# A change to a kernel

A Trainium2 kernel in raw Bass. Each change is traced through the code before it is run; then its result is given, and at the end why.

## The inputs

From the reference program:

~~~python
kernel_name = 'mk_gnn_preln_d4_gnn_r8_5c631a'
~~~

The reference program's inputs, by name, type and shape:

~~~text
x: float32 [12500, 64]
src: int32 [200000]
dst: int32 [200000]
edge_attr_64: float32 [200000, 64]
edge_weight: float32 [200000]
edge_weight_n2: float32 [200000]
L0_gnn_msg_W1: float32 [192, 64]
L0_gnn_msg_b1: float32 [64]
L0_gnn_msg_W2: float32 [64, 64]
L0_gnn_msg_b2: float32 [64]
L0_gnn_upd_W1: float32 [128, 64]
L0_gnn_upd_b1: float32 [64]
L0_gnn_upd_W2: float32 [64, 64]
L0_gnn_upd_b2: float32 [64]
L1_gnn_W: float32 [64, 64]
L1_gnn_b: float32 [64]
L1_gnn_deg_coeff: float32 [2]
L1_gnn_coeff_param: float32 [3]
L1_gnn_scale_param: float32 [1]
L2_gnn_W1_l: float32 [64, 64]
L2_gnn_b1_l: float32 [64]
L2_gnn_W1_r: float32 [64, 64]
L2_gnn_W2_l: float32 [64, 64]
L2_gnn_b2_l: float32 [64]
L2_gnn_W2_r: float32 [64, 64]
L3_gnn_attn_w: float32 [128, 1]
L3_gnn_lin_w: float32 [64, 128]
L3_gnn_lin_b: float32 [64]
~~~

## The kernel

This version passes the check below. Parts that the changes do not touch are left out, as marked.

~~~python
from contextlib import ExitStack
import concourse.bass as bass
from concourse import mybir
P = 128
D = 64
TPC = 8
CE = P * TPC
U = 4
GT = 10
NEG = -1.0e30
BIG = 1.0e30
TOP = 96
SB = 256
TG = 30
GE = P * TG
KF = 5
# ... lines 17 to 26 left out
        self.sem, self.before = sem, 0
    def at(self, g):
        return self.before + g + 1
def gnn_kernel(nc, a, out):
# ... lines 31 to 34 left out
    NPAD = NT * P
# ... lines 36 to 40 left out
    NGR = -(-E // GE)
    NSB = -(-N // SB)
    TWICE_G = NGR * GE - E
    assert NGR % 2 and NSB % 2 and NSB // 2 == 24 and E >= GE
    with ExitStack() as ctx:
        def sb(name, shape, dt=F32):
            return ctx.enter_context(nc.sbuf_tensor(name, shape, dt))
        def sem(name):
            return ctx.enter_context(nc.semaphore(name))
# ... lines 50 to 64 left out
        X = sb("X", [P, NT, D])
# ... lines 66 to 85 left out
        before_j = sb("before_j", [TG, TG], BF16)
# ... lines 87 to 107 left out
        ps = ctx.enter_context(nc.psum_tensor("ps", [P, 8, 512], F32))
# ... lines 109 to 126 left out
        with nc.Block() as block:
# ... lines 128 to 161 left out
            def _(pool):
                pool.memset(ident[:], 0.0).then_inc(s_i, 1)
                pool.memset(lower[:], 1.0).then_inc(s_i, 1)
                pool.iota(iota_f[:], [[1, P]], base=0, channel_multiplier=0, allow_small_or_imprecise_dtypes=True).then_inc(s_i, 1)
                pool.iota(trash[:], [[1, 1]], base=N, channel_multiplier=1, allow_small_or_imprecise_dtypes=True).then_inc(s_i, 1)
                pool.wait_ge(s_i, 4)
                pool.affine_select(out=ident[:], in_=ident[:], compare_op=ALU.not_equal, fill=1.0, base=0,
                                   pattern=[[-1, P]], channel_multiplier=1).then_inc(s_i, 1)
                pool.affine_select(out=lower[:], in_=lower[:], compare_op=ALU.is_gt, fill=0.0, base=0,
# ... lines 171 to 173 left out
                pool.memset(before_j[:], 1.0).then_inc(s_i, 1)
                pool.memset(ones30[:], 1.0).then_inc(s_i, 1)
                pool.iota(iota256[:], [[1, SB]], base=1, channel_multiplier=0, allow_small_or_imprecise_dtypes=True).then_inc(s_i, 1)
                pool.iota(iota_p1[:], [[P, 2]], base=1, channel_multiplier=1, allow_small_or_imprecise_dtypes=True).then_inc(s_i, 1)
                pool.wait_ge(s_i, 12)
                pool.affine_select(out=upper[:], in_=upper[:], compare_op=ALU.is_gt, fill=0.0, base=0,
                                   pattern=[[1, P]], channel_multiplier=-1).then_inc(s_i, 1)
                pool.affine_select(out=before_j[:], in_=before_j[:], compare_op=ALU.is_gt, fill=0.0, base=0,
# ... lines 182 to 212 left out
        def tiles_of(b, n, lo, hi):
            return ps[:, b, 0:n * SPAN].rearrange("p (t m) -> p t m", m=SPAN)[:, :, lo:hi]
# ... lines 215 to 229 left out
        def phase(name, take, plan, rows):
            with ExitStack() as scratch:
                used = []
                def pair(n, shape):
                    return [scratch.enter_context(nc.sbuf_tensor(f"{name}_{n}{k}", shape, F32)) for k in range(2)]
# ... lines 235 to 243 left out
                def done(ins, step):
                    if step not in steps:
                        steps[step] = Step(sem("node_" + step))
                    if step not in used:
                        used.append(step)
                    ins.then_inc(steps[step].sem, 1)
                def after(eng, step, g, back=0):
                    if step not in steps:
                        steps[step] = Step(sem("node_" + step))
                    if not (isinstance(g, int) and g < back):
                        eng.wait_ge(steps[step].sem, steps[step].at(g - back))
                def rows_left(eng, k, s, turn):
                    if not (isinstance(turn, int) and turn < 2):
                        eng.wait_ge(out_sem[k][s], outs[k] + (turn - 1) * 16)
                def store(k):
                    table, buf, cols, step, _ = rows[k]
                    def f(sp, g, s, turn):
                        after(sp, step, g)
                        hold(sp)
                        with nc.allow_non_contiguous_dma("a column of scores"):
                            sp.dma_start(node_rows(table, g), group_of(T, g) if buf == "T" else src_of[buf][s][:, :, 0:cols]).then_inc(out_sem[k][s], 16)
# ... lines 265 to 280 left out
                def v_mean(dve, g, s, turn):
                    after(dve, "mean", g)
                    for b, t0, n in parts:
                        ins = dve.tensor_tensor(tN[s][:, t0:t0 + n, :], tiles_of(FIRST + b, n, 0, D),
                                                each(rdeg[:, bass.ds(g * GT + t0, n)], n), ALU.mult)
# ... lines 286 to 289 left out
                    if take == "sage1":
                        after(dve, "hi", g, 2)
# ... lines 292 to 296 left out
                def v_soft(dve, g, s, turn):
# ... lines 298 to 304 left out
                    for b, t0, n in parts:
                        ins = dve.tensor_tensor(tN[s][:, t0:t0 + n, :], tiles_of(FIRST + b, n, 0, D), each(st[s][:, 1, t0:t0 + n], n), ALU.mult)
# ... lines 307 to 311 left out
                def v_xc(dve, g, s, turn):
# ... lines 313 to 317 left out
                    done(dve.tensor_scalar(st[s][:, 1, :], st[s][:, 0, :], 1.0 / D, None, ALU.mult), "avg")
# ... lines 319 to 323 left out
                def v_h(dve, g, s, turn):
# ... lines 325 to 327 left out
                    done(dve.scalar_tensor_tensor(hN[s][:, :, 0:D], xc[s][:], 0.0, each(st[s][:, 4, :]), ALU.max, ALU.mult), "h")
# ... lines 329 to 333 left out
                def v_rest(dve, g, s, turn):
                    after(dve, "hi", g)
# ... lines 336 to 354 left out
                def v_wh(dve, g, s, turn):
# ... lines 356 to 362 left out
                    dve.scalar_tensor_tensor(group_of(X, g), rN[s][:, :, 0:D], coef[:, 12:13], group_of(X, g), ALU.mult, ALU.add)
# ... lines 364 to 386 left out
                def a_hi(act, g, s, turn):
                    after(act, "row" if take == "msg" else "h", g)
                    hold(act)
                    done(act.activation(piece(g, 0), whole(s), ACT.Copy), "hi")
# ... lines 391 to 446 left out
                def p_own(pe, g, s, turn):
                    after(pe, "hT", g)
                    if take == "msg":
                        after(pe, "pre", g, -2 if not isinstance(g, int) or g + 2 < NG else -(NG - 1 - g))
# ... lines 451 to 465 left out
                def groups(eng, plan):
                    def iteration(i, k, hi):
                        for lag, f in plan:
                            s = k - lag
                            if s < hi and not (isinstance(i, int) and i * 2 + s < 0):
# ... lines 471 to 476 left out
                    for k in range(2, 2 + max(lag for lag, _ in plan)):
# ... lines 478 to 481 left out
                def _(sp):
                    if sync_plan:
                        groups(sp, sync_plan)
# ... lines 485 to 488 left out
                def _(dve):
# ... lines 490 to 492 left out
                    groups(dve, [(lag, made["v_" + f]) for lag, f in plan["v"]])
                ones[0] += total_ones[0]
                @block.scalar
                def _(act):
                    if plan["a"]:
                        groups(act, [(lag, made["a_" + f]) for lag, f in plan["a"]])
                @block.tensor
                def _(pe):
                    if ones[0]:
                        pe.wait_ge(s_ones, ones[0])
                    groups(pe, [(lag, made["p_" + f]) for lag, f in plan["p"]])
# ... lines 504 to 539 left out
        def edge_pass(name, stages, src_table, cols, bufs, programs, rows_user, oh_user="sums", win_user="pre",
                      last_stage="acc", win_table=None, wcols=0, edges=False, oht=F32):
            with ExitStack() as scope:
                S = {n: scope.enter_context(nc.semaphore(f"{name}_{n}")) for n in stages.split()}
                loaded = [scope.enter_context(nc.semaphore(f"{name}_loaded{k}")) for k in range(2)]
                def buf(n, shape, dt=F32, k=2):
                    return [scope.enter_context(nc.sbuf_tensor(f"{name}_{n}{i}", shape, dt)) for i in range(k)]
# ... lines 547 to 565 left out
                with nc.Fori(0, rounds) as r:
                    def at(c, back=0):
                        return c + (1 + U - back)
                    def chunks(eng, *stages):
                        def iteration(i, k, lo, hi):
                            for lag, body in stages:
                                s = k - lag
                                if lo <= s < hi:
                                    body((i * U) + s, s % U, i + (s // U + 1), isinstance(i, int) and i * U + s == C - 1)
# ... lines 575 to 579 left out
                        for k in range(U + max(lag for lag, _ in stages)):
# ... lines 581 to 586 left out
                    def run(eng, key):
                        chunks(eng, *[(lag, lambda c, h, turn, last, f=f: f(K, eng, c, h, turn)) for lag, f in programs[key]])
# ... lines 589 to 597 left out
                    with nc.Block() as block:
                        if load_inc:
                            @block.sync
                            def _(sp):
                                def body(c, h, turn, last):
                                    b = h % 2
                                    if win_table is not None:
                                        first = sp.value_load(base_i[0:1, bass.ds(c, 1)], min_val=0, max_val=N)
                                        sp.wait_ge(S[win_user], at(c, 2))
                                        hold(sp)
                                        with nc.allow_non_contiguous_dma("a window's column"):
                                            sp.dma_start(B["win"][b][:], win_table[bass.ds(first, P), 0:wcols]).then_inc(loaded[b], 16)
                                    if edges:
                                        sp.wait_ge(S["edge_turned"], at(c, 2))
                                        hold(sp)
                                        lo = E - CE if last else c * CE
                                        rows = a["edge_attr_64"][bass.ds(lo, CE), :].rearrange("(p j) d -> p j d", j=TPC)
                                        sp.dma_start(B["edge"][b][:], rows).then_inc(loaded[b], 16)
                                chunks(sp, (0, body))
# ... lines 617 to 684 left out
        def msg_dve_split(K, dve, c, h, turn):
            S, B, at, b = K["S"], K["B"], K["at"], h % 2
            hi, mid, lo = (B["winp"][b][:, k * D:(k + 1) * D] for k in range(3))
            K["wait_loads"](dve, h, turn)
            dve.wait_ge(S["pre"], at(c, 2))
            dve.tensor_copy(hi, B["win"][b][:]).then_inc(S["wp_hi"], 1)
            dve.wait_ge(S["wp_hi"], at(c))
            dve.tensor_tensor(B["wrest"][b][:], B["win"][b][:], hi, ALU.subtract).then_inc(S["wp_rest"], 1)
# ... lines 693 to 741 left out
        def group_setup():
            with ExitStack() as scope:
                def buf(n, shape, dt=F32):
                    return scope.enter_context(nc.sbuf_tensor("g_" + n, shape, dt))
# ... lines 746 to 749 left out
                hi = buf("hi", [P, NGR])
                in_, made, cut, turned, saved, plus, weighed = (scope.enter_context(nc.semaphore("g_" + n))
                                                          for n in ("in", "made", "cut", "turned", "saved", "plus", "weighed"))
                with nc.Block() as block:
# ... lines 754 to 764 left out
                    def _(pool):
                        pool.wait_ge(made, 4)
                        for t, fill in ((blk, -1.0), (dst, float(N))):
                            pool.affine_select(out=t[:, NGR - 1, :], in_=t[:, NGR - 1, :], compare_op=ALU.is_gt, fill=fill,
                                               base=1 - TWICE_G, pattern=[[1, TG]], channel_multiplier=TG).then_inc(cut, 1)
                    @block.vector
                    def _(dve):
                        dve.wait_ge(in_, 128)
                        dve.tensor_scalar(ew2[:], ew2[:], coef[:, 0:1], coef[:, 1:2], ALU.mult, ALU.add)
                        dve.drain()
                        dve.scalar_tensor_tensor(soft_p[:], ew2[:], -1.0, ew2[:], ALU.mult, ALU.min).then_inc(plus, 1)
# ... lines 776 to 778 left out
                        dve.tensor_scalar(part[:], src[:], 1.0 / SB, 0.5 / SB - 0.5, ALU.mult, ALU.add).then_inc(made, 1)
# ... lines 780 to 782 left out
                        dve.scalar_tensor_tensor(part[:], blk[:], -float(SB), src[:], ALU.mult, ALU.add)
                        dve.tensor_copy(recs[:, :, 0, :], blk[:]).then_inc(made, 1)
                        dve.drain()
                        dve.tensor_scalar(recs[:, :, 1, :], part[:], 1.0, None, ALU.add).then_inc(made, 1)
                        dve.wait_ge(made, 6)
                        dve.tensor_reduce(lo_hi[:, 0, :], dst[:], AX, ALU.min)
                        dve.tensor_reduce(lo_hi[:, 1, :], dst[:], AX, ALU.max).then_inc(made, 1)
                        dve.tensor_tensor(part[:], src[:], dst[:], ALU.not_equal)
                        dve.wait_ge(plus, 3)
                        dve.scalar_tensor_tensor(ew2[:], ew2[:], 0.0, soft_p[:], ALU.max, ALU.add)
                        dve.drain()
                        dve.tensor_tensor(ew[:], ew[:], ew2[:], ALU.mult)
                        dve.drain()
                        dve.tensor_tensor(ew[:], ew[:], part[:], ALU.mult).then_inc(weighed, 1)
                        dve.wait_ge(weighed, 1)
                        dve.tensor_copy(recs[:, :, 2, :], ew[:]).then_inc(weighed, 1)
                        dve.drain()
                        dve.tensor_tensor(ew[:], ew[:], recs[:, :, 2, :], ALU.subtract)
                        dve.drain()
                        dve.tensor_copy(recs[:, :, 3, :], ew[:]).then_inc(weighed, 1)
                        dve.drain()
                        dve.tensor_tensor(recs[:, :, 4, :], ew[:], recs[:, :, 3, :], ALU.subtract).then_inc(weighed, 1)
                        dve.wait_ge(turned, 1)
                        dve.tensor_reduce(ends[:, 0:1], ps[0:NGR, 0, 0:P], AX, ALU.min)
                        dve.tensor_reduce(ends[:, 1:2], ps[0:NGR, 1, 0:P], AX, ALU.max).then_inc(made, 1)
                        dve.wait_ge(turned, 2)
                        dve.tensor_copy(gbase0[:], ps[:, 2, 0:NGR])
                        dve.tensor_copy(gbase[:], ps[:, 2, 0:NGR])
                        dve.tensor_copy(hi[:], ps[:, 3, 0:NGR])
                        dve.tensor_scalar(lim[:], iota_f[:, 0:NT // 2], float(SB), None, ALU.mult)
                        dve.drain()
                        dve.tensor_copy(gbase_i[:], gbase[0:1, :])
                        dve.tensor_tensor(hi[:], hi[:], gbase0[:], ALU.subtract)
                        dve.drain()
                        dve.tensor_reduce(gstate[:, 0:1], hi[:], AX, ALU.max)
                        dve.drain()
                        dve.tensor_scalar(lim[:], lim[:], gstate[:, 0:1], None, ALU.is_le)
                        dve.drain()
                        dve.tensor_reduce(gstate[:, 1:2], lim[:], AX, ALU.add)
                        dve.drain()
                    @block.scalar
                    def _(act):
                        act.wait_ge(plus, 1)
                        act.activation(soft_p[:], soft_p[:], ACT.Exp).then_inc(plus, 1)
                        act.wait_ge(plus, 2)
                        act.activation(soft_p[:], soft_p[:], ACT.Ln, bias=small[:, 1:2]).then_inc(plus, 1)
                    @block.tensor
                    def _(pe):
                        pe.wait_ge(made, 7)
                        for k in range(2):
                            ins = pe.transpose(ps[0:NGR, k, 0:P], lo_hi[:, k, :], ident[:])
                        ins.then_inc(turned, 1)
                        pe.wait_ge(made, 8)
                        for k in range(2):
                            ins = pe.matmul(ps[:, 2 + k, 0:NGR], bc(ends[:, k:k + 1], [NGR, P]), ident[0:NGR, 0:NGR], start=True, stop=True)
                        ins.then_inc(turned, 1)
                with nc.Block() as block:
                    @block.sync
                    def _(sp):
                        for s in (in_, made, cut, turned, saved, plus, weighed):
                            sp.sem_clear(s)
        def need(eng, sem, value):
            if not (isinstance(value, int) and value <= 0):
                eng.wait_ge(sem, value)
        def build_slots(name, groups, depth, final):
            with ExitStack() as scope:
                S = {n: scope.enter_context(nc.semaphore(f"{name}_{n}")) for n in
                     "iota oh fields tot tots carry cnt most prod rank dlo off inside late slot ohslot routed base ids turned rows".split()}
                loaded = [scope.enter_context(nc.semaphore(f"{name}_loaded{k}")) for k in range(depth)]
                left = [scope.enter_context(nc.semaphore(f"{name}_left{k}")) for k in range(depth)]
                def buf(n, shape, dt=F32, k=depth):
                    return [scope.enter_context(nc.sbuf_tensor(f"{name}_{n}{i}", shape, dt)) for i in range(k)]
                iota_s, iota_slot = buf("iota_s", [P, NSB, TG], BF16, 1)[0], buf("iota_slot", [P, P, TG], BF16, 1)[0]
                recb, recf = buf("recb", [P, KF, TG], BF16), buf("recf", [P, TG])
                oh, carry, totS = buf("oh", [P, NSB, TG], BF16), buf("carry", [TG, NSB, TG], BF16), buf("totS", [TG, NSB], BF16)
                prod, t = buf("prod", [P, NSB, TG]), buf("t", [P, 4, TG])
                dlo, slot = buf("dlo", [P, TG], BF16), buf("slot", [P, TG], BF16)
                fields, ohslot = buf("fields", [P, KF, NSB, TG], BF16), buf("ohslot", [P, P, TG], BF16)
                cols, ids, rows = buf("cols", [P, 3, NSB]), buf("ids", [P, 2 * NSB], BF16), buf("rows", [2 * NSB, P], BF16)
                flat = lambda v: v.rearrange("p s j -> p (s j)")
                over_j = lambda v, n: v.rearrange("p (s o) -> p s o", o=1).broadcast_to([v.shape[0], n, TG])
                over_s = lambda v, n: v.rearrange("p (o j) -> p o j", o=1).broadcast_to([v.shape[0], n, TG])
# ... lines 865 to 901 stand in the diff
                    sp.dma_start(pair_rows[:, 1, bass.ds(g * P, P)], rows[b][NSB:2 * NSB, :]).then_inc(left[b], 16)
                    sp.dma_start(dcol[bass.ds(g, 1)].rearrange("o p n -> p (o n)"), cols[b][:, 1, :]).then_inc(left[b], 16)
                    sp.dma_start(scol[:, bass.ds(g * NSB, NSB)], cols[b][:, 0, :]).then_inc(left[b], 16)
                    sp.dma_start(bcol[:, bass.ds(g * NSB, NSB)], cols[b][:, 2, :]).then_inc(left[b], 16)
                def dve_body(dve, g, b, turn):
                    dve.wait_ge(S["cnt"], at(g, depth))
                    dve.wait_ge(loaded[b], (turn + 1) * 32)
                    dve.tensor_tensor(oh[b][:], iota_s[:], over_s(recb[b][:, 0, :], NSB), ALU.is_equal).then_inc(S["oh"], 1)
                    dve.tensor_scalar(dlo[b][:], recf[b][:], gbase[:, bass.ds(g, 1)], -1.0, ALU.subtract, ALU.subtract).then_inc(S["dlo"], 1)
                    dve.tensor_scalar(t[b][:, 0, :], recf[b][:], gbase[:, bass.ds(g, 1)], SB / 2 - 0.5, ALU.subtract, ALU.subtract).then_inc(S["off"], 1)
                    dve.wait_ge(S["routed"], at(g, depth))
                    dve.wait_ge(S["oh"], at(g))
# ... lines 914 to 924 stand in the diff
                    dve.tensor_tensor(flat(prod[b][:]).rearrange("p (k n) -> p k n", n=NB), ps[:, 1:4, 0:NB], flat(oh[b][:]).rearrange("p (k n) -> p k n", n=NB),
                                      ALU.mult).then_inc(S["prod"], 1)
                    dve.tensor_tensor(cmax[:], cmax[:], ps[:, 7, 256:256 + NSB], ALU.max).then_inc(S["most"], 1)
                    dve.wait_ge(S["prod"], at(g))
                    dve.tensor_reduce(t[b][:, 2, :], prod[b][:].rearrange("p s j -> p j s"), AX, ALU.add).then_inc(S["rank"], 1)
                    dve.wait_ge(S["rank"], at(g))
                    dve.tensor_scalar(t[b][:, 3, :], t[b][:, 2, :], gstate[:, 2:3], -1.0, ALU.subtract, ALU.subtract).then_inc(S["late"], 1)
                    dve.wait_ge(S["late"], at(g))
                    dve.wait_ge(S["inside"], at(g))
                    dve.scalar_tensor_tensor(slot[b][:], t[b][:, 1, :], float(SB // 2) ** 2, t[b][:, 3, :], ALU.is_lt, ALU.mult).then_inc(S["slot"], 1)
                    dve.wait_ge(S["slot"], at(g))
                    dve.tensor_tensor(ohslot[b][:], iota_slot[:], over_s(slot[b][:], P), ALU.is_equal).then_inc(S["ohslot"], 1)
                def dve_weight(dve, g, b, turn):
                    dve.wait_ge(S["routed"], at(g))
                    dve.wait_ge(left[b], turn * 96 + 96)
                    dve.tensor_reduce(cols[b][:, 2, :], ps[:, 4 + b, 2 * NSB:5 * NSB].rearrange("p (k s) -> p s k", s=NSB), AX, ALU.add).then_inc(S["base"], 1)
                def act_body(act, g, b, turn):
                    act.wait_ge(S["tot"], at(g))
                    act.wait_ge(S["carry"], at(g, depth))
                    act.activation(totS[b][:], ps[0:TG, 0, 0:NSB], ACT.Copy).then_inc(S["tots"], 1)
# ... lines 945 to 954 stand in the diff
                    pe.wait_ge(S["tots"], at(g, 1))
                    for j in range(TG):
                        ins = pe.matmul(ps[0:TG, 0, 0:NSB], select[:, TG - 1 - j:2 * TG - 1 - j], oh[b][:, :, j], start=(j == 0), stop=(j == TG - 1))
                    ins.then_inc(S["tot"], 1)
                    pe.wait_ge(S["most"], at(g, 1))
                    for k in range(3):
                        pe.matmul(ps[:, 1 + k, 0:NB], upper[:], flat(oh[b][:])[:, k * NB:(k + 1) * NB], start=True, stop=False)
                    pe.wait_ge(S["carry"], at(g))
# ... lines 963 to 971 stand in the diff
                def pe_turn(pe, g, b, turn):
                    pe.wait_ge(S["ids"], at(g))
                    pe.wait_ge(S["rows"], at(g, 1))
                    hold(pe)
                    pe.transpose(ps[0:2 * NSB, 6, 0:P // 2].bitcast(BF16), ids[b][:], ident_b[:]).then_inc(S["turned"], 1)
# ... lines 977 to 983 stand in the diff
                            else:
                                sp.wait_ge(left[k], groups * 96 + 96)
                        hold(sp)
                    @block.gpsimd
                    def _(pool):
                        pool.iota(iota_s[:], [[1, NSB], [0, TG]], base=0, channel_multiplier=0, allow_small_or_imprecise_dtypes=True).then_inc(S["iota"], 1)
                        pool.iota(iota_slot[:], [[1, P], [0, TG]], base=1, channel_multiplier=0, allow_small_or_imprecise_dtypes=True).then_inc(S["iota"], 1)
                    @block.vector
                    def _(dve):
                        for s in S.values():
                            dve.sem_inc(s, depth)
# ... lines 995 to 1010 stand in the diff
                        for s in [*S.values(), *loaded, *left, s_held]:
                            sp.sem_clear(s)
        def slot_rounds(dve):
            dve.tensor_reduce(gstate[:, 3:4], cmax[:], AX, ALU.max)
            dve.drain()
            dve.tensor_scalar(gstate[:, 3:4], gstate[:, 3:4], -1.0, None, ALU.add)
            dve.drain()
            dve.tensor_scalar(cmax[:, 0:TG], iota_f[:, 0:TG], float(P), gstate[:, 3:4], ALU.mult, ALU.is_le)
            dve.drain()
            dve.tensor_reduce(gstate[:, 4:5], cmax[:, 0:TG], AX, ALU.add)
            dve.drain()
            dve.tensor_tensor(gstate[:, 5:6], gstate[:, 4:5], gstate[:, 1:2], ALU.mult)
            dve.drain()
            dve.tensor_scalar(gstate[:, 6:7], gstate[:, 5:6], 1.5, float(NGR - 1), ALU.is_gt, ALU.mult)
            dve.drain()
            dve.tensor_scalar(gstate[:, 6:7], gstate[:, 6:7], 1.0, None, ALU.add)
            dve.tensor_copy(rounds2_i[:], gstate[0:1, 5:6])
            dve.drain()
            dve.tensor_copy(rebuild_i[:], gstate[0:1, 6:7])
            dve.drain()
        def next_slots(dve):
            r, wrap, w, last = (gstate[:, k:k + 1] for k in (7, 8, 9, 10))
            dve.tensor_scalar(r, r, 1.0, None, ALU.add)
            dve.drain()
            dve.tensor_tensor(wrap, r, gstate[:, 4:5], ALU.is_ge)
            dve.tensor_tensor(last, r, gstate[:, 4:5], ALU.is_lt)
            dve.drain()
            dve.tensor_tensor(r, r, last, ALU.mult)
            dve.tensor_tensor(w, w, wrap, ALU.add)
            dve.drain()
            dve.tensor_tensor(last, w, gstate[:, 1:2], ALU.is_lt)
            dve.drain()
            dve.tensor_tensor(w, w, last, ALU.mult)
            dve.tensor_scalar(gstate[:, 2:3], r, float(P), None, ALU.mult)
            dve.drain()
            dve.tensor_scalar(gstate[:, 11:12], w, float(SB), None, ALU.mult)
            dve.drain()
            dve.tensor_scalar(gbase[:], gbase0[:], gstate[:, 11:12], float(N), ALU.add, ALU.min)
            dve.drain()
            dve.tensor_copy(gbase_i[:], gbase[0:1, :])
            dve.drain()
        def run_steps(eng, n, iterations, tail, stages):
            def step(i, k, hi):
                for lag, f in stages:
                    s = k - lag
                    if s >= hi:
                        continue
                    if s >= 0:
                        f(eng, i, s)
                    elif not (isinstance(i, int) and i == 0):
                        f(eng, i - 1, s + n)
            for k in range(n):
                step(0, k, n)
            with eng.Fori(1, iterations) as i:
                for k in range(n):
                    step(i, k, n)
            for k in range(tail + max(lag for lag, _ in stages)):
                step(iterations, k, tail)
        STEPS, BATCH, RING = NSB // 2 + 1, 5, 5
        QS = -(-NGR // PC)
        W65 = D + 1
        WIN = NGR * 2 * 3 * W65
        def att_slots():
            with ExitStack() as scope:
                S = {n: scope.enter_context(nc.semaphore(f"att_{n}")) for n in
                     "block ohT ohs gathered taken prod dot guard recip sim pos neg weight v hi rest mid lo summed red added".split()}
                rows_in = [scope.enter_context(nc.semaphore(f"att_rows_in{k}")) for k in range(4)]
                win_in = [scope.enter_context(nc.semaphore(f"att_win_in{k}")) for k in range(QS)]
                cols_in = scope.enter_context(nc.semaphore("att_cols_in"))
                rounds = nc.values_load(rounds2_i[0:1, 0:1], min_val=1, max_val=NT * TG)
                rebuild = nc.values_load(rebuild_i[0:1, 0:1], min_val=1, max_val=NGR)
                def flow(eng, *stages):
                    run_steps(eng, 2 * QS, NSB // 2, QS, stages)
                def place(i, s):
                    return i * 2 + s // QS, s % QS, i * (2 * QS) + s, min(PC, NGR - PC * (s % QS))
                with nc.Fori(0, rounds) as r:
                    with ExitStack() as inner:
                        def buf(n, shape, dt=F32, k=2):
                            return [inner.enter_context(nc.sbuf_tensor(f"att_{n}{i}", shape, dt)) for i in range(k)]
                        near = acc[:, 0:WIN // 2].bitcast(BF16).rearrange("p (g h k d) -> p g h k d", g=NGR, h=2, k=3)
                        left = acc[:, WIN // 2:NPAD]
                        RW = 2 * PC * P
                        rows = [left[:, k * (RW // 2):(k + 1) * (RW // 2)].bitcast(BF16).rearrange("p (f n) -> p f n", f=2) for k in range(2)]
                        rows += [t[:] for t in buf("rows", [P, 2, PC * P], BF16)]
                        prod = left[:, RW:RW + PC * W65].rearrange("p (c d) -> p c d", d=W65)
                        srcs = keep[:, 0:NGR * NSB].rearrange("p (g s) -> p g s", s=NSB)
                        base = keep[:, NGR * NSB:2 * NGR * NSB].rearrange("p (g s) -> p g s", s=NSB)
# ... lines 1098 to 1102 left out
                        def sp_load(sp, i, s):
# ... lines 1104 to 1107 left out
                            if isinstance(i, int) and i == 0 and s < QS:
# ... lines 1109 to 1111 left out
                        def act_block(act, b, k):
# ... lines 1113 to 1119 left out
                            act.activation(own[k][:, 1, :], base[:, :, one].rearrange("p g o -> p (g o)"), ACT.Copy, scale=coef[:, 10:11])
                            act.activation(own[k][:, 2, :], base[:, :, one].rearrange("p g o -> p (g o)"), ACT.Copy, scale=coef[:, 11:12]).then_inc(S["block"], 1)
                        def act_next(act, i, s):
                            b, q, n, m = place(i, s)
                            if q == QS // 2 and not (isinstance(i, int) and i * 2 + s // QS == NSB - 1):
# ... lines 1125 to 1130 left out
                        def act_hi(act, i, s):
# ... lines 1132 to 1134 left out
                            act.activation(Vp[s % 4][:, 0:m, 0:D], V[s % 2][:, 0:m, :], ACT.Copy).then_inc(S["hi"], 1)
# ... lines 1136 to 1139 left out
                        def dve_v(dve, i, s):
# ... lines 1141 to 1144 left out
                            dve.tensor_tensor(V[s % 2][:, 0:m, :], C_[s % 4][:, 0:m, 0:D], w, ALU.mult).then_inc(S["v"], 1)
                        def dve_rest(dve, i, s):
                            b, q, n, m = place(i, s)
                            dve.wait_ge(S["hi"], n + 1)
# ... lines 1149 to 1162 left out
                        def dve_weight(dve, i, s):
# ... lines 1164 to 1167 left out
                            dve.tensor_tensor(prod[:, 0:m, :], ps[:, s % 2, 0:m * W65].rearrange("p (c d) -> p c d", d=W65), C_[s % 4][:, 0:m, :], ALU.mult).then_inc(S["prod"], 1)
# ... lines 1169 to 1179 left out
                            dve.tensor_tensor(t[:, 3, 0:m], t[:, 1, 0:m], t[:, 2, 0:m], ALU.mult).then_inc(S["sim"], 1)
                            dve.wait_ge(S["sim"], n + 1)
                            dve.scalar_tensor_tensor(t[:, 4, 0:m], t[:, 3, 0:m], 0.0, mine[:, 1, :], ALU.max, ALU.mult).then_inc(S["pos"], 1)
                            dve.scalar_tensor_tensor(t[:, 5, 0:m], t[:, 3, 0:m], 0.0, mine[:, 2, :], ALU.min, ALU.mult).then_inc(S["neg"], 1)
# ... lines 1184 to 1196 left out
                        def pe_gather(pe, i, s):
# ... lines 1198 to 1200 left out
                            if isinstance(i, int) and i == 0 and s < QS:
# ... lines 1202 to 1224 left out
                        with nc.Block() as block:
                            @block.sync
                            def _(sp):
                                sp.dma_start(keep[:, 0:NGR * NSB], scol[:]).then_inc(cols_in, 16)
                                sp.dma_start(keep[:, NGR * NSB:2 * NGR * NSB], bcol[:]).then_inc(cols_in, 16)
                                with nc.allow_non_contiguous_dma("rows for every partition"):
                                    flow(sp, (0, sp_load))
                            @block.vector
                            def _(dve):
                                flow(dve, (0, dve_turned), (3, dve_lo), (1, dve_weight), (1, dve_v), (2, dve_rest), (6, dve_add))
# ... lines 1235 to 1250 left out
        def slot_sums(name):
            with ExitStack() as scope:
# ... lines 1253 to 1257 left out
                def flow(eng, *stages):
                    run_steps(eng, 2 * STEPS, NGR // 2, STEPS, stages)
# ... lines 1260 to 1262 left out
                with nc.Fori(0, rounds) as r:
                    with ExitStack() as inner:
                        def buf(n, shape, dt=F32, k=2):
                            return [inner.enter_context(nc.sbuf_tensor(f"{name}_{n}{i}", shape, dt)) for i in range(k)]
# ... lines 1267 to 1343 left out
                        def pe_turn(pe, i, s):
# ... lines 1345 to 1353 left out
                        with nc.Block() as block:
                            @block.sync
                            def _(sp):
                                with nc.allow_non_contiguous_dma("rows for every partition"):
# ... lines 1358 to 1367 left out
                            def _(pe):
                                flow(pe, (0, pe_gather), (2, pe_sum), (16, pe_turn))
# ... lines 1370 to 1422 left out
        def soft_dve_top(K, dve, c, h, turn):
# ... lines 1424 to 1439 left out
            dve.scalar_tensor_tensor(q[:, 5:7], q[:, 3:5], 0.01, q[:, 3:5], ALU.mult, ALU.max).then_inc(S["l"], 1)
# ... lines 1441 to 1445 left out
        def soft_dve_score(K, dve, c, h, turn):
# ... lines 1447 to 1453 left out
            dve.scalar_tensor_tensor(e[:, 1], e[:, 0], 0.01, e[:, 0], ALU.mult, ALU.max).then_inc(S["e2"], 1)
# ... lines 1455 to 1458 left out
        def soft_dve_msg(K, dve, c, h, turn):
# ... lines 1460 to 1462 left out
            dve.tensor_tensor(B["msg"][b][:], B["G"][h][:, :, 0:D + 1], wide(B["e"][b][:, 4], D + 1), ALU.mult).then_inc(S["msg"], 1)
        def soft_dve_add(K, dve, c, h, turn):
# ... lines 1465 to 1469 left out
            dve.tensor_tensor(w, w, ps[0:D + 1, 5, b * P:(b + 1) * P], ALU.mult).then_inc(S["scaled"], 1)
# ... lines 1471 to 1491 left out
        with nc.Block() as block:
# ... lines 1493 to 1501 left out
            def _(dve):
# ... lines 1503 to 1509 left out
                dve.scalar_tensor_tensor(coef[:, 7:8], coef[:, 6:7], -1.0, coef[:, 6:7], ALU.mult, ALU.min).then_inc(c_v, 1)
# ... lines 1511 to 1519 left out
                dve.tensor_scalar(coef[:, 10:13], coef[:, 10:13], coef[:, 9:10], coef[:, 6:7], ALU.mult, ALU.mult).then_inc(c_v, 1)
# ... lines 1521 to 1540 left out
                dve.tensor_scalar(lim, iota_f[:, 0:NT], float(P), None, ALU.mult).then_inc(c_v, 1)
# ... lines 1542 to 1580 left out
        phase("after_msg", "msg", {"v": [(4, "rest"), (2, "xc"), (1, "z"), (2, "var"), (2, "h"), (3, "wh"), (1, "x_msg"), (3, "norm2"), (4, "lo")],
                                   "a": [(2, "square"), (2, "std"), (0, "sums"), (2, "hT"), (1, "zT"), (4, "mid"), (3, "wh_square"), (3, "norm"), (3, "hi")],
# ... lines 1583 to 1585 left out
        phase("after_att", "prop", {"v": [(1, "xc"), (1, "var"), (2, "rest"), (2, "own"), (1, "h"), (2, "lo")],
                                    "a": [(1, "square"), (1, "std"), (2, "mid"), (1, "hi"), (1, "hT")],
# ... lines 1588 to 1590 left out
        phase("after_sage1", "sage1", {"v": [(1, "mean"), (2, "rest"), (2, "own"), (2, "lo")], "a": [(0, "sums"), (1, "hi"), (2, "mid"), (1, "hT")],
# ... lines 1592 to 1642 left out
~~~

## The check

Each version is built for the chip and then run in the instruction-level simulator with its race detector on. The run must end, and the outputs must be finite and agree with the reference within bounds. A version can fail by a data race, a semaphore race, a deadlock, NaN or inf, wrong values, a read of memory that it has not written, or a refusal by the build. The simulator fills memory that was never written with NaN and refuses most reads of bytes that still belong to an earlier tile. The race detector takes semaphore waits and drains, with what follows from them, as order. Queue order serves between TensorE's matmuls and transposes, except in the row-tile case below; on another engine it does not order a compute instruction's write after an earlier compute instruction's read, whatever the distance. It also counts as data races, when nothing orders them, two engines on one PSUM bank and 32-partition quadrant, reads included; two matmuls from different row tiles of one tiling mode into one bank and quadrant; and two Pool instructions in which different Q7 cores both read or both write the same 16 partitions, the cores being counted from each operand's start partition. A wait on an engine's compute instruction covers its earlier compute instructions. Most reads of SBUF or PSUM bytes last written under another tensor's name are refused, padding included.

## Change 1, to the kernel above

~~~diff
--- before.py
+++ after.py
@@ -865,37 +865,32 @@
                 NB = NSB * TG // 3
                 def at(g, back=0):
                     return g + (1 + depth - back)
-                def every(eng, body, late=None):
+                def every(eng, *stages):
                     if not isinstance(groups, int):
                         with eng.Fori(0, groups) as i:
-                            body(eng, i, 0, i)
-                            if late:
-                                late(eng, i, 0, i)
+                            for lag, f in sorted(stages, key=lambda stage: stage[0]):
+                                f(eng, i, 0, i)
                         return
-                    def turn(i, k):
-                        body(eng, i * depth + k, k, i)
-                        if late and not (isinstance(i, int) and i == 0 and k == 0):
-                            if k:
-                                late(eng, i * depth + k - 1, k - 1, i)
-                            else:
-                                late(eng, i * depth - 1, depth - 1, i - 1)
+                    def step(i, k, hi):
+                        for lag, f in stages:
+                            s = k - lag
+                            if s < hi and not (isinstance(i, int) and i * depth + s < 0):
+                                f(eng, i * depth + s, s % depth, i + s // depth)
                     for k in range(depth):
-                        turn(0, k)
+                        step(0, k, depth)
                     with eng.Fori(1, groups // depth) as i:
                         for k in range(depth):
-                            turn(i, k)
-                    for k in range(groups % depth):
-                        turn(groups // depth, k)
-                    if late:
-                        k = (groups - 1) % depth
-                        late(eng, groups - 1, k, (groups - 1) // depth)
+                            step(i, k, depth)
+                    for k in range(groups % depth + max(lag for lag, _ in stages)):
+                        step(groups // depth, k, groups % depth)
                 def sp_body(sp, g, b, turn):
-                    sp.wait_ge(S["ohslot"], at(g, depth))
+                    sp.wait_ge(S["fields"], at(g, depth))
                     hold(sp)
                     sp.dma_start(recb[b][:].rearrange("p k j -> p (k j)"), rec_b[bass.ds(g, 1)].rearrange("o p n -> p (o n)")).then_inc(loaded[b], 16)
                     sp.dma_start(recf[b][:], rec_f[bass.ds(g, 1)].rearrange("o p n -> p (o n)")).then_inc(loaded[b], 16)
                 def sp_store(sp, g, b, turn):
                     sp.wait_ge(S["rows"], at(g))
+                    sp.wait_ge(S["base"], at(g))
                     hold(sp)
                     sp.dma_start(srow[bass.ds(g, 1)].rearrange("o (s n) -> (o s) n", n=P), rows[b][0:NSB, :]).then_inc(left[b], 16)
                     sp.dma_start(pair_rows[:, 0, bass.ds(g * P, P)], rows[b][0:NSB, :]).then_inc(left[b], 16)
@@ -914,11 +909,11 @@
                     dve.tensor_tensor(fields[b][:, 0], oh[b][:], over_s(recb[b][:, 1, :], NSB), ALU.mult)
                     dve.wait_ge(S["dlo"], at(g))
                     dve.tensor_tensor(fields[b][:, 1], oh[b][:], over_s(dlo[b][:], NSB), ALU.mult)
+                    dve.wait_ge(S["tots"], at(g))
+                    dve.tensor_tensor(carry[b][:], over_j(totS[b][:], NSB), over_s(before_j[:], NSB), ALU.mult).then_inc(S["carry"], 1)
                     for k in range(2, KF):
                         ins = dve.tensor_tensor(fields[b][:, k], oh[b][:], over_s(recb[b][:, k, :], NSB), ALU.mult)
                     ins.then_inc(S["fields"], 1)
-                    dve.wait_ge(S["tots"], at(g))
-                    dve.tensor_tensor(carry[b][:], over_j(totS[b][:], NSB), over_s(before_j[:], NSB), ALU.mult).then_inc(S["carry"], 1)
                     dve.wait_ge(S["off"], at(g))
                     dve.tensor_tensor(t[b][:, 1, :], t[b][:, 0, :], t[b][:, 0, :], ALU.mult).then_inc(S["inside"], 1)
                     dve.wait_ge(S["cnt"], at(g))
@@ -945,10 +940,11 @@
                 def act_store(act, g, b, turn):
                     act.wait_ge(S["routed"], at(g))
                     act.wait_ge(left[b], turn * 96 + 96)
-                    act.wait_ge(S["base"], at(g))
                     act.activation(cols[b][:, 0:2, :].rearrange("p k s -> p (k s)"), ps[:, 4 + b, 0:2 * NSB], ACT.Copy)
                     act.activation(ids[b][:], ps[:, 4 + b, 0:2 * NSB], ACT.Copy).then_inc(S["ids"], 1)
+                def act_rows(act, g, b, turn):
                     act.wait_ge(S["turned"], at(g))
+                    act.wait_ge(left[b], turn * 96 + 96)
                     act.activation(rows[b][:], ps[0:2 * NSB, 6, 0:P // 2].bitcast(BF16), ACT.Copy).then_inc(S["rows"], 1)
                 def pe_body(pe, g, b, turn):
                     pe.wait_ge(S["oh"], at(g))
@@ -963,9 +959,11 @@
                     for k in range(3):
                         pe.matmul(ps[:, 1 + k, 0:NB], ones30[:], flat(carry[b][:])[:, k * NB:(k + 1) * NB], start=False, stop=True)
                     pe.matmul(ps[:, 7, 256:256 + NSB], ones30[:], totS[b][:], start=True, stop=True).then_inc(S["cnt"], 1)
+                def pe_route(pe, g, b, turn):
                     pe.wait_ge(S["ohslot"], at(g))
                     pe.wait_ge(S["fields"], at(g))
                     pe.wait_ge(S["ids"], at(g, depth))
+                    pe.wait_ge(S["base"], at(g, depth))
                     for j in range(TG):
                         ins = pe.matmul(ps[:, 4 + b, 0:KF * NSB], ohslot[b][:, :, j], fields[b][:, :, :, j], start=(j == 0), stop=(j == TG - 1))
                     ins.then_inc(S["routed"], 1)
@@ -977,7 +975,7 @@
                 with nc.Block() as block:
                     @block.sync
                     def _(sp):
-                        every(sp, sp_body, sp_store)
+                        every(sp, (0, sp_body), (2, sp_store))
                         for k in range(depth):
                             if isinstance(groups, int):
                                 sp.wait_ge(left[k], 96 + 96 * ((groups - k + depth - 1) // depth))
@@ -995,16 +993,16 @@
                         for s in left:
                             dve.sem_inc(s, 96)
                         dve.wait_ge(S["iota"], depth + 2)
-                        every(dve, dve_body, dve_weight)
+                        every(dve, (2, dve_weight), (0, dve_body))
                         dve.drain()
                         if final:
                             slot_rounds(dve)
                     @block.scalar
                     def _(act):
-                        every(act, act_body, act_store)
+                        every(act, (0, act_body), (2, act_rows), (1, act_store))
                     @block.tensor
                     def _(pe):
-                        every(pe, pe_body, pe_turn)
+                        every(pe, (0, pe_body), (2, pe_turn), (1, pe_route))
                 with nc.Block() as block:
                     @block.sync
                     def _(sp):
~~~

### Trace

1. Hunks, in order.
- `every` now takes `(lag, f)` stages. Stage `f` at step (i,k) handles group `i*depth+k-lag`, slot `s % depth`, turn `i + s//depth`.
- `sp_body` waits on `S["fields"]` instead of `S["ohslot"]` before loading `recb[b]` and `recf[b]`.
- `sp_store` adds a wait on `S["base"]`.
- `dve_body` moves the `carry` write ahead of `fields[b][:, 2:KF]`.
- `act_store` loses `act.wait_ge(S["base"], at(g))`. It reads bank `4+b`.
- The `rows` copy from bank 6 becomes `act_rows`, with its own `left[b]` wait.
- The routing matmuls into bank `4+b` become `pe_route`, with a new wait on `base` at `at(g, depth)`.
- Lags: SP body 0, store 2. DVE weight 2, body 0. ACT body 0, rows 2, store 1. PE body 0, turn 2, route 1.

2. Counting. The assertions give NSB = 49 (odd, `NSB // 2 == 24`), so NB = 490. Every `S` starts at `depth`, so `at(g)` is met by group g's increment and `at(g, depth)` by group g-depth's. The calls of `build_slots` are left out, so `depth` is not printed. Banks 6 and 7 have other users, so `4+b` implies depth ≤ 2. The static path is traced with depth 2. The dynamic path uses b = 0 and runs the stages sorted by lag.

3. Loop by hand, depth 2, odd groups G = 2m+1.
- Step (0,0): lag 0 runs g=0. Lags 1 and 2 give a negative group and are skipped.
- Step (0,1): lag 0 runs g=1, lag 1 runs g=0.
- Step (i,0) in the loop: lag 1 has s=-1, so g=2i-1, b=1, turn i-1. Lag 2 has s=-2, so g=2i-2, b=0, turn i-1.
- Tail: k runs 0..2 with hi=1. k=0 runs g=2m, 2m-1 and 2m-2. k=1 runs lag 1 at g=2m and lag 2 at g=2m-1. k=2 runs lag 2 at g=2m.
- SP and DVE also have maximum lag 2 and cover the same range.
Each stage visits each group once, with b = g%2 and turn = g//2.

4. Queue contents at step n.
- SP: load(n), store(n-2).
- DVE: weight(n-2), body(n).
- ACT: body(n), rows(n-2), store(n-1).
- PE: body(n), turn(n-2), route(n-1).

5. Can these queues wait on each other in a cycle?
- SP load(n) needs fields(n-2), from DVE step n-2.
- DVE weight(n-2) needs routed(n-2), from PE step n-1, and `left[b]` ≥ turn*96+96, which is store(n-4) from SP step n-2.
- DVE body(n) needs load(n), then tots(n) from ACT body(n). That needs tot(n) from PE body(n), which needs oh(n), issued earlier in the DVE body.
- PE turn(n-2) needs ids(n-2) from ACT step n-1 and rows(n-3), also ACT step n-1.
- ACT rows(n-2) needs turned(n-2), which follows PE body(n). PE body(n) needs carry(n), which needs tots(n), which ACT issues before rows(n-2).
- PE route(n-1) needs ohslot(n-1) and fields(n-1) from DVE step n-1, ids(n-3) from ACT step n-2, and base(n-3) from DVE step n-1.
- ACT store(n-1) needs routed(n-1) and SP store(n-3) from SP step n-1.
- SP store(n-2) needs rows(n-2) and base(n-2), and neither needs anything SP issues after load(n).
Every edge points backward in step or forward within one chain, so the static path has no deadlock. In the dynamic path the order is PE body, route, turn; ACT body, store, rows; DVE body, weight. It runs through as well.

6. Is the load over `recb`/`recf` of group g-2 still safe? The readers of `recf` are the `dlo` and `off` instructions. The readers of `recb` are `oh` and `fields` 0, 2, 3 and 4. The last of them is `ins.then_inc(S["fields"], 1)`, and the check counts a wait on it as covering earlier DVE instructions. Closed by `sp.wait_ge(S["fields"], at(g, depth))`.

7. The moved `carry`. It still follows `dve.wait_ge(S["tots"], at(g))`. Its overwrite of `carry[b]`, read by PE for g-2, follows `dve.wait_ge(S["cnt"], at(g, depth))`. The `fields` writes still follow `routed` at `at(g, depth)` and `oh` at `at(g)`. The move breaks no order.

8. `cols[b]`, `ids[b]` and `rows[b]`.
- ACT writes `cols[b][:, 0:2]` and DVE writes `cols[b][:, 2]`, each behind its `left[b]` wait.
- `sp_store` waits on rows(g). That instruction is later on ACT than store(g), so the wait covers the `cols` copy. The new base(g) wait covers DVE's column.
- `rows[b]` is rewritten behind the new `left[b]` wait.
- The `left[b]` threshold stays exact: store(g) cannot issue before rows(g) and base(g), which come after those waits.
- `ids[b]` rewrite against the transpose of g-2: ACT store(g) waits routed(g). At PE step g+1 route(g) follows turn(g-1), and turn(g-2) was at step g, so that wait covers it.
These buffers are ordered.

9. Bank `4+b`, write after read. route(g) waits ids(g-2) for ACT's reads and base(g-2) for DVE's read. Both readers of the previous use have finished. Bank 6 is guarded by `rows` at `at(g, 1)` and by `turned`.

10. Bank `4+b`, the two readers of group g.
- ACT: `act.activation(cols[b][:, 0:2, :]..., ps[:, 4 + b, 0:2 * NSB], ACT.Copy)` and the `ids` copy read columns 0:98 on all 128 partitions.
- DVE: `dve.tensor_reduce(cols[b][:, 2, :], ps[:, 4 + b, 2 * NSB:5 * NSB]...)` reads columns 98:245 of the same bank on all 128 partitions.
- Before the change `act.wait_ge(S["base"], at(g))` put ACT's reads after DVE's. That line is gone.
- Does DVE weight(g) now follow ACT store(g)? For g=0 it waits routed(0) and `left[0]` ≥ 96, which the initial `sem_inc` meets. Earlier on the DVE queue is body(1), whose waits reach ACT only through tots(1). ACT issues tots(1) before store(0). PE's cnt(1) comes from PE step 1, before any wait on `ids` for group 0. turn(0) does wait ids(0), but it sits at PE step 2, which weight(0) does not wait for.
- Does ACT store(0) follow weight(0)? It waits routed(0) and `left[0]` ≥ 96. base(0) is waited on only by SP store(0) and route(2), both later.
- A middle group g is the same: `left[b]` covers store(g-2), hence rows(g-2), which ACT issues just before store(g-1) and a step before store(g).
- The last group has the same two waits.
Both readers are released by the same routed(g) increment with no order between them. The Trainium skill, page "PSUM — Partial Sum Buffer", states that a ScalarE read and a VectorE read of one bank and quadrant collide even on disjoint columns. The check counts this pairing as a data race.

11. The dynamic path has the same gap. weight(i) follows body(i), store(i) follows ACT body(i), and both wait only on routed(i) and `left[0]`.

12. No shape, dtype, buffer or semaphore is new, and every operand keeps its engine, so space and legality are unchanged.

13. Weighing. The deadlock, buffer-reuse and semaphore questions close in steps 5 to 9. Step 10 leaves ACT and DVE reading bank 4 unordered from group 0 onward, a missing edge that holds on every schedule. The forecast is a PSUM bank data race between `act_store` and `dve_weight` in the first `build_slots` call.

Verdict before the run: it fails with a data race (chance of passing: 7 in 100).

### Result

The version failed with a data race.

~~~text
PsumBankConflict: PSUM bank conflict (core 0): DVE READ(ps) and the earlier Activation READ(ps) both use PSUM bank 4, partitions 0-31, and nothing orders them: the earlier instruction is Activation instruction #59 and engine DVE is only synchronized with Activation instructions through #57.
Prior Instruction I-1608 : ACT Activation out=[dt.bfloat16@slots_ids0_set:[[98, 128], [1, 98]]] in=[dt.float32@ps_set+2048:[[4096, 128], [1, 98]], 0, 1, 0] func=ActivationFunctionType.Copy  update:S[slots_ids]++1
Current Instruction I-1459 : DVE TensorReduce wait:S[slots_left0]>=R[DVE_tmp_1456] out=[dt.float32@slots_cols0_set+98:[[147, 128], [1, 49]]] in=[dt.float32@ps_set+2146:[[4096, 128], [1, 49], [49, 3]]] op=AluOpType.add axis=AxisListType.X  update:S[slots_base]++1
  Fi
~~~

## Trying a fix

Step 10 found this: the DVE `TensorReduce` I-1459 is `dve_weight`, and ACT I-1608, which increments `slots_ids`, is the `ids` copy, both on bank 4. `dve_weight` must wait on `ids`; restoring ACT's `base` wait would deadlock, because weight now runs one step after store.

~~~diff
--- before.py
+++ after.py
@@ -932,4 +932,5 @@
                 def dve_weight(dve, g, b, turn):
                     dve.wait_ge(S["routed"], at(g))
+                    dve.wait_ge(S["ids"], at(g))
                     dve.wait_ge(left[b], turn * 96 + 96)
                     dve.tensor_reduce(cols[b][:, 2, :], ps[:, 4 + b, 2 * NSB:5 * NSB].rearrange("p (k s) -> p s k", s=NSB), AX, ALU.add).then_inc(S["base"], 1)
~~~

The `ids` increment follows both ACT reads of bank `4 + b`, so the wait puts the DVE read after them; `base` still guards the next routing matmuls. The risk is a cycle: weight(n-2) at DVE step n needs store(n-2) at ACT step n-1, which needs only step n-1 or earlier work. The dynamic path also runs through, since store(i) needs routed(i), not weight(i). A fault hidden behind this one remains possible, but the other banks and buffers look ordered. Chance of passing: 88 in 100.

The patched version passed the check.

The run confirms that the added order clears the reported conflict and that no other fault shows under the check; the patched version was not run on a chip. The patch cures the fault and gives up only the overlap of the two engines' reads of one bank, which the rule forbids. Every hunk keeps its purpose: ACT's store still does not wait for `dve_weight` of its own group.

The try's sentence that restoring ACT's `base` wait would deadlock is false by the code. On the static path, store(g) at ACT step g+1 would wait for weight(g) at DVE step g+2. That needs routed(g) from PE step g+1 and store(g-2) from SP step g. The DVE body(g+1) ahead of it needs tots(g+1), which ACT issues before store(g). None of this needs store(g), so there is no cycle. On the dynamic path weight(i) does not need store(i) either. Restoring the wait would also order the two reads, but it would hold ACT's store until DVE's weight and so take back that removal. No run tested it.

## Why change 1 failed

The check's rule decides the case: two engines on one PSUM bank and quadrant need an order, reads included. Before the change `act.wait_ge(S["base"], at(g))` supplied it.

The Trainium skill, page "PSUM — Partial Sum Buffer", states that overlapping ScalarE and VectorE reads there raise `PSUM_COLLISION` and mostly return wrong data, so on a chip that error and wrong values would be expected whenever the reads overlap (not run).

The trace in hindsight. Step 10 decided it: it named both readers, columns 0:98 and 98:245, and the removed `base` wait. Its statement that "rows(g-2), which ACT issues just before store(g-1) and a step before store(g)" holds on recount: the ACT queue at step g is body(g), rows(g-2), store(g-1), and store(g) is at step g+1.

Step 2 inferred `depth` from bank use, the calls being left out; bank 4 and `slots_left0` fit b = 0 but do not print `depth` or the group. The patched version keeps the other hunks, so its pass supports steps 5 to 9 together, in the simulator only. Step 11's dynamic-path gap is not shown by the message; the added wait stands in `dve_weight` itself and so covers that path too.

To carry over. When re-pipelining moves or drops a semaphore wait, list every engine that touches each PSUM bank and check that any two accesses by different engines to the same bank and quadrant, reads included, are still ordered against each other. A shared wait on the producing matmul does not order two readers against each other, and disjoint columns do not remove the need for that order.
